# A change to a kernel

A Trainium2 kernel in raw Bass. Each change is traced through the code before it is run; then its result is given, and at the end why.

## The inputs

From the reference program:

~~~python
kernel_name = 'mk_vit_tower_d4_tok_img256_r4_88068c'
~~~

The reference program's inputs, by name, type and shape:

~~~text
x: float32 [128, 64, 64, 1]
L0_tok_p_w: float32 [32, 3]
L0_tok_p_b: float32 [32]
L0_tok_fw: float32 [4, 2, 32, 32, 12, 12, 2]
L0_tok_w1_w: float32 [4, 32, 32]
L0_tok_w1_b: float32 [4, 32]
L0_tok_w2_w: float32 [4, 32, 32]
L0_tok_w2_b: float32 [4, 32]
L0_tok_q1_w: float32 [4, 32]
L0_tok_q1_b: float32 [4]
L0_tok_q2_w: float32 [1, 4]
L0_tok_q2_b: float32 [1]
L0_attn_q_weight: float32 [64, 64]
L0_ffn_gate_w: float32 [64, 8]
L0_ffn_gate_b: float32 [8]
L0_ffn_w1: float32 [8, 64, 256]
L0_ffn_b1: float32 [8, 256]
L0_ffn_w2: float32 [8, 256, 64]
L0_ffn_b2: float32 [8, 64]
L1_attn_wqv_w: float32 [1536, 64]
L1_attn_wqv_b: float32 [1536]
L1_attn_wk: float32 [8, 64]
L1_attn_fanin_w: float32 [64, 64]
L1_attn_fanin_b: float32 [64]
L1_ffn_router_w: float32 [8, 64]
L1_ffn_w1: float32 [8, 64, 64]
L1_ffn_b1: float32 [8, 64]
L1_ffn_w2: float32 [8, 64, 64]
L1_ffn_b2: float32 [8, 64]
L2_attn_Wqkv: float32 [192, 64]
L2_attn_ln1_g: float32 [64]
L2_attn_ln1_b: float32 [64]
L2_attn_W1: float32 [64, 64]
L2_attn_b1: float32 [64]
L2_attn_W2: float32 [64, 64]
L2_attn_b2: float32 [64]
L2_attn_ln2_g: float32 [64]
L2_attn_ln2_b: float32 [64]
L2_ffn_Wr: float32 [64, 8]
L2_ffn_br: float32 [8]
L2_ffn_W1: float32 [8, 64, 128]
L2_ffn_b1: float32 [8, 128]
L2_ffn_W2: float32 [8, 128, 64]
L2_ffn_b2: float32 [8, 64]
L2_ffn_gamma: float32 [64]
L2_ffn_beta: float32 [64]
L3_attn_w_norm1: float32 [64]
L3_attn_w_qkv: float32 [64, 192]
L3_attn_w_out: float32 [64, 64]
L3_attn_b_out: float32 [64]
L3_attn_w_norm2: float32 [64]
L3_ffn_W_gat: float32 [64, 16]
L3_ffn_att_src: float32 [4, 4]
L3_ffn_att_dst: float32 [4, 4]
L3_ffn_b_gat: float32 [16]
L3_ffn_ln_gamma: float32 [16]
L3_ffn_ln_beta: float32 [16]
L3_ffn_W1: float32 [4, 64, 128]
L3_ffn_b1: float32 [4, 128]
L3_ffn_W2: float32 [4, 128, 64]
L3_ffn_b2: float32 [4, 64]
L3_ffn_edge_index: int32 [2, 262144]
~~~

## The kernel

This version passes the check below. Parts that the changes do not touch are left out, as marked.

~~~python
import numpy as np
from contextlib import ExitStack, contextmanager
import concourse.bass as bass
from concourse import mybir
F32 = mybir.dt.float32
I32 = mybir.dt.int32
BF16 = mybir.dt.bfloat16
ALU = mybir.AluOpType
ACT = mybir.ActivationFunctionType
AX = mybir.AxisListType.X
P = 128
NB = 128
S = 64
D = 64
TILES = NB * S // P
IT = 16
STEPS = TILES // IT
GT = 4
G = IT // GT
class Tower:
    def __init__(self, nc, ctx):
        self.nc = nc
        self.ctx = ctx
        self.bank = [ctx.enter_context(nc.psum_tensor(f"bank{i}", [P, 512], F32)) for i in range(8)]
# ... lines 25 to 29 left out
        self.ident, self.ones, self.upto, self.before, self.iota = c["ident"], c["ones"], c["upto"], c["before"], c["iota"]
# ... lines 31 to 34 left out
    def sb(self, name, shape, dt=F32, ctx=None):
        n = self.built[name] = self.built.get(name, 0) + 1
        return (ctx or self.ctx).enter_context(self.nc.sbuf_tensor(name if n == 1 else f"{name}_{n}", list(shape), dt))
    def sem(self, name):
        if name not in self.sems:
            self.sems[name] = self.ctx.enter_context(self.nc.semaphore(name))
        return self.sems[name]
    @contextmanager
    def stage(self, *names):
        nc = self.nc
        own = [n for n in names if n not in self.sems]
        held = self.ctx.enter_context(ExitStack())
        for n in own:
            self.sems[n] = held.enter_context(nc.semaphore(n))
# ... lines 49 to 60 left out
class Chain:
    def __init__(self, eng, sem):
        self.eng, self.sem, self.n = eng, sem, 0
    def link(self, ins):
        self.n += 1
        ins.then_inc(self.sem, 1)
        self.eng.wait_ge(self.sem, self.n)
def bc(ap, n):
    return ap.unsqueeze(2).broadcast_to([ap.shape[0], ap.shape[1], n])
LAYERS, CH, M1, M2 = 4, 32, 12, 12
KX, KYG, KQ = 2 * M1, 3, 4
GI = 32
# ... lines 73 to 171 left out
def fno_prelude(t, d, f):
    nc = t.nc
    NM = KYG * KX * 2
# ... lines 175 to 177 left out
        sb = lambda name, shape: t.sb("fp_" + name, shape, ctx=ctx)
        raw = sb("raw", [P, 2, NM * CH])
        turned = sb("turned", [P, 2, NM * CH])
# ... lines 181 to 262 left out
            def _(act):
                for l in range(LAYERS):
                    if l >= 2:
                        act.wait_ge(kept[l % 2], 16 * 2 * KQ * (l // 2))
                    act.wait_ge(fold_turned, NW * (l + 1))
                    plain = turned[:, l % 2, :].rearrange("p (m r c) -> p m r c", r=2, c=CH)
                    cross = crossed[:, l % 2, :].rearrange("p (m r c) -> p m r c", r=2, c=CH)
                    act.activation(cross[:, :, 0, :], plain[:, :, 1, :], ACT.Copy, scale=-1.0)
                    act.activation(cross[:, :, 1, :], plain[:, :, 0, :], ACT.Copy).then_inc(fold_crossed, 1)
class Fno:
    def __init__(self, t, ctx, d):
        sb = lambda name, shape: t.sb("f_" + name, shape, ctx=ctx)
# ... lines 275 to 285 left out
def fno(t, d, ranks):
# ... lines 287 to 290 left out
    NM = KYG * KX * 2
    NF = NM * GI // 512
    ORDER = [kg * 3 + k8 for k8 in range(3) for kg in range(3)]
    with ExitStack() as ctx:
# ... lines 295 to 297 left out
        sb = lambda name, shape, dt=F32: t.sb("f_" + name, shape, dt, ctx=ctx)
# ... lines 299 to 322 left out
        with t.stage(*names) as (block, g_loaded, x0_done, x0_moved, x1_done, x1_moved, lift_done, lift_moved, q0_done, q0_moved,
# ... lines 324 to 473 left out
                def turn(u):
                    pe.wait_ge(x_moved, 6 * u + 6)
                    for n in range(16):
                        kq, c2 = n // 4, n % 4
                        i = u * 16 + n
                        if i >= 4:
                            pe.wait_ge(t_moved, i - 3)
                        for c1 in range(4):
                            last = pe.transpose(t.bank[4 + n % 4][0:96, c1 * 96:(c1 + 1) * 96], vv[0:96, kq, c2 * 4 + c1, :], t.ident[0:96, 0:96])
                        last.then_inc(t_done, 1)
# ... lines 484 to 662 left out
            def _(v):
                c = Chain(v, own)
                def rank_part(n):
# ... lines 666 to 675 left out
                    lo, hi = rank_items(n)
# ... lines 677 to 688 left out
                for u in range(UNITS):
                    gi = u // LAYERS
                    for ch in range(CHUNKS):
# ... lines 692 to 695 left out
                        for hf in range(2):
                            q = qa[:, hf, ch * 512:(ch + 1) * 512]
                            last = v.tensor_tensor(q, q, t.bank[4 + hf][:, :], ALU.add)
                        last.then_inc(q_added, 1)
                    if not last_of(u):
                        for pos in range(NF):
# ... lines 702 to 705 left out
                            if pos == 0:
                                c.link(add)
                                dc = spec[0:CH, 0, 0, 0, :]
# ... lines 709 to 826 stand in the diff
    c.link(v.tensor_reduce(key, val, AX, ALU.max))
    c.link(v.tensor_tensor(pick, val, bc(key, e), ALU.is_equal))
    c.link(v.tensor_tensor(pick, pick, order, ALU.mult))
    c.link(v.tensor_reduce(tmp, pick, AX, ALU.max))
    c.link(v.tensor_tensor(pick, pick, bc(tmp, e), ALU.is_equal))
# ... lines 832 to 909 left out
        self.mean = t.sb("e2_mean", [D + 1, P], ctx=ctx)
# ... lines 911 to 993 left out
def experts(t, name, make_gate, E, F, act_fn, w1, b1, w2, b2, pick, base, finish, gain=None, shift=None, beside=None):
# ... lines 995 to 1001 left out
        sb = lambda n, shape: t.sb(f"{name}_{n}", shape, ctx=ctx)
        x = sb("x", [P, IT, 2, D])
        sq = sb("sq", [P, IT, D])
        mean, var = sb("mean", [P, IT]), sb("var", [P, IT])
        xt = sb("xt", [P, TILES * P])
# ... lines 1007 to 1023 left out
                    def _(sp):
                        scatter.fetch_all(sp, loaded)
# ... lines 1026 to 1277 left out
CT, CG = 8, 2
NC8 = TILES // CT
# ... lines 1280 to 1282 left out
        sb = lambda n, shape: t.sb(f"{name}_{n}", shape, ctx=ctx)
# ... lines 1284 to 1287 left out
        self.sq = sb("sq", [P, cs, CT, D])
        self.mean, self.var = sb("mean", [P, cs, CT]), sb("var", [P, cs, CT])
        self.xt = sb("xt", [D, 2, CT * P])
        self.low_q, self.ex_q = sb("low_q", [P, 512]), sb("ex_q", [P, 512])
        self.low_k, self.ex_k = sb("low_k", [P, CG, GT, D]), sb("ex_k", [P, CG, GT, D])
        self.qt = sb("qt", [P, 2, 512])
# ... lines 1294 to 1298 left out
def l2_attention(t, wq, wkv, g1, b1, w1, w2, g2, b2):
    nc = t.nc
    with ExitStack() as ctx:
        f = FlowBuffers(t, ctx, "a2", 3, 3)
        ft = t.sb("a2_ft", [D + 1, CT * P], ctx=ctx)
        x, y, z, c_, sq, mean, var = f.x, f.y, f.z, f.c, f.sq, f.mean, f.var
        chunk_of = lambda i: t.h[:, i * CT:(i + 1) * CT, :]
        has = lambda i: 0 <= i < NC8
# ... lines 1307 to 1310 left out
        q_bank, kv_bank, sum_bank, o_bank, t_bank, d_bank = t.bank[0], t.bank[1:3], t.bank[3], t.bank[4:6], t.bank[6], t.bank[7]
        with t.stage("z") as (block, zero):
            @block.vector
            def _(v):
                v.memset(f.yt[D:D + 1, :], 1.0)
                v.memset(ft[D:D + 1, :], 1.0)
                v.memset(f.va[:, :, :, D:D + 1], 1.0)
        names = ["own", "q_mm", "kv_mm", "sum_done", "out_done", "turn_done", "dense_done", "ex_q_done", "ex_k_done", "va_moved", "squared", "std_ready", "turn_moved",
                 "low_q_done", "low_k_done", "q_ready", "k_ready", "centred", "var_ready", "x_ready", "y_ready", "r_ready", "o_used", "d_used"]
        with t.stage(*names) as (block, own, q_mm, kv_mm, sum_done, out_done, turn_done, dense_done, ex_q_done, ex_k_done, va_moved, squared, std_ready, turn_moved,
                                 low_q_done, low_k_done, q_ready, k_ready, centred, var_ready, x_ready, y_ready, r_ready, o_used, d_used):
            @block.tensor
            def _(pe):
                def turn(src, ring, i, g, n):
                    if n >= 1:
                        pe.wait_ge(turn_moved, n)
                    for j in range(GT):
                        last = pe.transpose(t_bank[0:D, j * P:(j + 1) * P], src[:, i % ring, g * GT + j, :], t.ident[:, :])
                    last.then_inc(turn_done, 1)
# ... lines 1330 to 1346 left out
                def sums(i, g):
# ... lines 1348 to 1352 left out
                    for j in range(GT):
                        for hf in range(2):
                            rows = slice(hf * S, hf * S + S)
                            last = pe.matmul(sum_bank[rows, j * (D + 1):(j + 1) * (D + 1)], f.k[rows, i % 2, g * GT + j, :], f.va[rows, i % 2, g * GT + j, :], start=True, stop=True, skip_group_check=True)
                    last.then_inc(sum_done, 1)
                def outs(i, g):
# ... lines 1359 to 1363 left out
                    for j in range(GT):
                        for hf in range(2):
                            rows = slice(hf * S, hf * S + S)
# ... lines 1367 to 1369 left out
                def hidden(i, g, n):
                    pe.wait_ge(turn_moved, n)
                    pe.matmul(t_bank[0:D, :], w1, f.yt[:, g * 512:(g + 1) * 512], start=True, stop=True).then_inc(turn_done, 1)
                def dense(i, n):
# ... lines 1374 to 1376 left out
                    for j in range(CT):
                        last = pe.matmul(d_bank[:, j * D:(j + 1) * D], ft[:, j * P:(j + 1) * P], w2, start=True, stop=True)
                    last.then_inc(dense_done, 1)
                for s in range(-1, NC8 + 1):
                    n, m = turns_before(s), turns_of(s)
                    if has(s):
# ... lines 1383 to 1393 stand in the diff
                    if has(s + 1):
# ... lines 1395 to 1403 stand in the diff
            @block.scalar
            def _(act):
                for s in range(-1, NC8 + 2):
                    n, m = turns_before(s), turns_of(s)
                    if has(s):
# ... lines 1409 to 1413 left out
                        for g in range(CG):
                            if s >= 2:
                                act.wait_ge(sum_done, CG * (s - 2) + g + 1)
                            act.activation(f.va[:, s % 2, g * GT:(g + 1) * GT, 0:D], kv_bank[g][:, :].rearrange("p (j c) -> p j c", c=P)[:, :, D:2 * D], ACT.Copy).then_inc(va_moved, 1)
                    for k, slot in enumerate(slots(s)):
                        act.wait_ge(centred, squares_by(s - 1) + k + 1)
                        src = (x[:, (s + 1) % 3], y[:, (s - 1) % 2], c_[:])[slot]
                        act.activation(sq[:, slot], src, ACT.Square).then_inc(squared, 1)
                    lo, hi = slots(s)[0], slots(s)[-1] + 1
# ... lines 1423 to 1430 left out
                    if has(s - 1):
# ... lines 1432 to 1434 left out
                        for g in range(CG):
# ... lines 1436 to 1438 left out
                            act.activation(ft[0:D, g * 512:(g + 1) * 512], t_bank[0:D, :], ACT.Gelu).then_inc(turn_moved, 1)
            @block.vector
            def _(v):
                c = Chain(v, own)
                mask = t.heads[:].unsqueeze(1).broadcast_to([P, GT, D])
                mask8 = t.heads[:].rearrange("p (h e) -> p h e", e=HEADS8)[:, :, 0].unsqueeze(1).broadcast_to([P, GT, HEADS8])
                wide = lambda g: g.unsqueeze(1).broadcast_to([P, CT, D])
                key_part = lambda g: kv_bank[g][:, :].rearrange("p (j c) -> p j c", c=P)[:, :, 0:D]
                def lows(i):
                    v.wait_ge(q_mm, i + 1)
                    v.tensor_scalar(f.low_q[:], q_bank[:, :], 0.0, None, ALU.min).then_inc(low_q_done, 1)
                    for g in range(CG):
                        v.wait_ge(kv_mm, CG * i + g + 1)
                        v.tensor_scalar(f.low_k[:, g], key_part(g), 0.0, None, ALU.min).then_inc(low_k_done, 1)
                def finish_q(i):
                    v.wait_ge(ex_q_done, i + 1)
# ... lines 1455 to 1460 stand in the diff
                    v.wait_ge(sum_done, n + 1)
                    if n >= CG:
                        v.wait_ge(out_done, n - CG + 1)
                    got = sum_bank[:, 0:GT * (D + 1)].rearrange("p (j c) -> p j c", c=D + 1)
                    v.tensor_tensor(f.r[:, g, :, 0:D], got[:, :, 0:D], mask, ALU.mult)
                    v.tensor_tensor(f.r[:, g, :, D:D + HEADS8], got[:, :, D:D + 1].broadcast_to([P, GT, HEADS8]), mask8, ALU.mult).then_inc(r_ready, 1)
                def divide(i, g):
                    v.wait_ge(out_done, CG * i + g + 1)
                    o = o_bank[g][:, 0:GT * (D + HEADS8)].rearrange("p (j c) -> p j c", c=D + HEADS8)
                    den = f.den[:, g]
                    c.link(v.tensor_scalar(den, o[:, :, D:D + HEADS8], 1e-6, None, ALU.add))
                    c.link(v.reciprocal(den, den))
                    dst = z[:, i % 3, g * GT:(g + 1) * GT, :].rearrange("p j (h e) -> p j h e", e=HEADS8)
                    c.link(v.tensor_tensor(dst, o[:, :, 0:D].rearrange("p j (h e) -> p j h e", e=HEADS8), den.unsqueeze(3).broadcast_to([P, GT, HEADS8, HEADS8]), ALU.mult))
                    v.sem_inc(o_used, 1)
                def add_dense(i):
                    v.wait_ge(dense_done, i + 1)
                    c.link(v.tensor_tensor(z[:, i % 3], d_bank[:, :].rearrange("p (j d) -> p j d", d=D), y[:, i % 2], ALU.add))
                    v.sem_inc(d_used, 1)
                for s in range(-1, NC8 + 2):
                    a, b, d = s + 1, s - 1, s - 2
                    lo, hi = slots(s)[0], slots(s)[-1] + 1
                    if has(s):
                        lows(s)
                    if has(a):
                        c.link(v.tensor_reduce(mean[:, 0], chunk_of(a), AX, ALU.add))
# ... lines 1487 to 1535 stand in the diff
        f = FlowBuffers(t, ctx, "a3", 2, 2)
        small = t.sb("a3_small", [P, 3, CT], ctx=ctx)
        x, y, z, c_, sq, mean, var = f.x, f.y, f.z, f.c, f.sq, f.mean, f.var
        ms, std, both = small[:, 0, :], small[:, 1, :], small[:, 2, :]
        chunk_of = lambda i: t.h[:, i * CT:(i + 1) * CT, :]
        has = lambda i: 0 <= i < NC8
        squares_by = lambda s: min(s + 2, NC8) + min(max(s, 0), NC8)
        turns_before = lambda s: 2 * min(max(s + 1, 0), NC8) + 2 * min(max(s, 0), NC8)
        turns_of = lambda s: turns_before(s) + (2 if has(s + 1) else 0)
        q_bank, kv_bank, sum_bank, o_bank, t_bank, d_bank = t.bank[0], t.bank[1:3], t.bank[3], t.bank[4:6], t.bank[6], t.bank[7]
        with t.stage("z") as (block, zero):
            @block.vector
            def _(v):
                v.memset(f.yt[D:D + 1, :], 1.0)
                v.memset(f.va[:, :, :, D:D + 1], 1.0)
        names = ["own", "q_mm", "kv_mm", "sum_done", "out_done", "turn_done", "dense_done", "ex_q_done", "ex_k_done", "va_moved", "squared", "std_ready", "rms_ready", "turn_moved",
                 "low_q_done", "low_k_done", "q_ready", "k_ready", "centred", "var_ready", "ms_ready", "y_ready", "r_ready", "o_used", "d_used"]
        with t.stage(*names) as (block, own, q_mm, kv_mm, sum_done, out_done, turn_done, dense_done, ex_q_done, ex_k_done, va_moved, squared, std_ready, rms_ready, turn_moved,
                                 low_q_done, low_k_done, q_ready, k_ready, centred, var_ready, ms_ready, y_ready, r_ready, o_used, d_used):
            @block.tensor
            def _(pe):
                def turn(src, i, g, n):
                    if n >= 1:
                        pe.wait_ge(turn_moved, n)
                    for j in range(GT):
                        last = pe.transpose(t_bank[0:D, j * P:(j + 1) * P], src[:, i % 2, g * GT + j, :], t.ident[:, :])
                    last.then_inc(turn_done, 1)
# ... lines 1563 to 1579 left out
                def sums(i, g):
# ... lines 1581 to 1585 left out
                    for j in range(GT):
                        for hf in range(2):
                            rows = slice(hf * S, hf * S + S)
                            last = pe.matmul(sum_bank[rows, j * (D + 1):(j + 1) * (D + 1)], f.k[rows, i % 2, g * GT + j, :], f.va[rows, i % 2, g * GT + j, :], start=True, stop=True, skip_group_check=True)
                    last.then_inc(sum_done, 1)
                def outs(i, g):
# ... lines 1592 to 1594 left out
                    if n >= CG:
                        pe.wait_ge(o_used, n - CG + 1)
                    for j in range(GT):
                        for hf in range(2):
                            rows = slice(hf * S, hf * S + S)
                            at = (g * GT + j) * S
                            last = pe.matmul(o_bank[g][rows, j * (D + HEADS8):(j + 1) * (D + HEADS8)], f.qt[rows, i % 2, at:at + S], f.r[rows, g, j, :], start=True, stop=True, skip_group_check=True)
                    last.then_inc(out_done, 1)
                def dense(i, n):
# ... lines 1604 to 1606 left out
                    for j in range(CT):
                        last = pe.matmul(d_bank[:, j * D:(j + 1) * D], f.yt[:, j * P:(j + 1) * P], wo, start=True, stop=True)
                    last.then_inc(dense_done, 1)
# ... lines 1610 to 1629 stand in the diff
                for s in range(-1, NC8 + 1):
                    n, m = turns_before(s), turns_of(s)
                    lo, hi = (0 if has(s + 1) else 1), (2 if has(s - 1) else 1)
                    if has(s):
# ... lines 1634 to 1638 left out
                        for g in range(CG):
                            if s >= 2:
                                act.wait_ge(sum_done, CG * (s - 2) + g + 1)
                            act.activation(f.va[:, s % 2, g * GT:(g + 1) * GT, 0:D], kv_bank[g][:, :].rearrange("p (j c) -> p j c", c=P)[:, :, D:2 * D], ACT.Copy).then_inc(va_moved, 1)
                    if has(s + 1):
                        act.wait_ge(centred, s + 2)
                        act.activation(sq[:, 0], x[:, (s + 1) % 3], ACT.Square).then_inc(squared, 1)
# ... lines 1646 to 1658 left out
                    if has(s):
                        for g in range(CG):
# ... lines 1661 to 1663 left out
                            act.activation(f.yt[0:D, g * 512:(g + 1) * 512], t_bank[0:D, :], ACT.Copy).then_inc(turn_moved, 1)
            @block.vector
            def _(v):
# ... lines 1667 to 1669 left out
                wide = lambda g: g.unsqueeze(1).broadcast_to([P, CT, D])
                key_part = lambda g: kv_bank[g][:, :].rearrange("p (j c) -> p j c", c=P)[:, :, 0:D]
                def lows(i):
                    v.wait_ge(q_mm, i + 1)
                    v.tensor_scalar(f.low_q[:], q_bank[:, :], 0.0, None, ALU.min).then_inc(low_q_done, 1)
# ... lines 1675 to 1677 left out
                def finish_q(i):
                    v.wait_ge(ex_q_done, i + 1)
# ... lines 1680 to 1685 stand in the diff
                    v.wait_ge(sum_done, n + 1)
                    if n >= CG:
                        v.wait_ge(out_done, n - CG + 1)
                    got = sum_bank[:, 0:GT * (D + 1)].rearrange("p (j c) -> p j c", c=D + 1)
                    v.tensor_tensor(f.r[:, g, :, 0:D], got[:, :, 0:D], mask, ALU.mult)
                    v.tensor_tensor(f.r[:, g, :, D:D + HEADS8], got[:, :, D:D + 1].broadcast_to([P, GT, HEADS8]), mask8, ALU.mult).then_inc(r_ready, 1)
                def divide(i, g):
                    v.wait_ge(out_done, CG * i + g + 1)
                    o = o_bank[g][:, 0:GT * (D + HEADS8)].rearrange("p (j c) -> p j c", c=D + HEADS8)
                    den = f.den[:, g]
                    c.link(v.tensor_scalar(den, o[:, :, D:D + HEADS8], 1e-6, None, ALU.add))
                    c.link(v.reciprocal(den, den))
                    dst = z[:, i % 2, g * GT:(g + 1) * GT, :].rearrange("p j (h e) -> p j h e", e=HEADS8)
                    v.tensor_tensor(dst, o[:, :, 0:D].rearrange("p j (h e) -> p j h e", e=HEADS8), den.unsqueeze(3).broadcast_to([P, GT, HEADS8, HEADS8]), ALU.mult).then_inc(o_used, 1)
                for s in range(-1, NC8 + 1):
                    a, d = s + 1, s - 1
                    lo, hi = (0 if has(a) else 1), (2 if has(d) else 1)
# ... lines 1703 to 1729 left out
                    v.wait_ge(std_ready, s + 2)
# ... lines 1731 to 1736 left out
                    if has(s):
                        masked(s, 0)
                    if has(a):
                        v.wait_ge(rms_ready, a + 1)
                        c.link(v.reciprocal(std, both))
                        if a >= 2:
                            v.wait_ge(turn_done, turns_of(a - 3))
# ... lines 1744 to 1758 stand in the diff
THIRD_SENDS = 296
ACT_SLOTS = 2
STEP_SENDS = 4
def l1_attention(t, wq, wk, wvf, wvb, fan, fan_b, by_row):
# ... lines 1763 to 1767 left out
    with ExitStack() as ctx:
        sb = lambda name, shape: t.sb("a1_" + name, shape, ctx=ctx)
        x = sb("x", [P, GP, 2, D])
        sq = sb("sq", [P, GP, D])
        mean = sb("mean", [P, GP])
        var = sb("var", [P, GP])
        xt = sb("xt", [D + 1, 2, GP, P])
# ... lines 1775 to 1790 left out
        sums, den_b, turn_b, q_b, any_b, out_b = t.bank[0:2], t.bank[2], t.bank[3], t.bank[4:6], t.bank[6], t.bank[7]
# ... lines 1792 to 1798 left out
            def _(v):
                v.memset(xt[D:D + 1, :, :, :], 1.0)
                v.memset(xq[D:D + 1, :, :, :], 1.0)
# ... lines 1802 to 1805 left out
            def _(p):
                for k in range(TILES):
                    p.wait_ge(top_done, V16 * k + 1)
                    by_row.send_some(p, FIRST_SENDS + k * TILE_SENDS, TILE_SENDS, sent[k % SENDS])
                for one in sent:
                    p.wait_ge(one, 16 * TILE_SENDS * TILES // SENDS)
# ... lines 1812 to 1839 left out
                def add(g):
                    v.wait_ge(fan_done, g + 1)
                    hg = t.h[:, g * GP:(g + 1) * GP, :]
                    v.tensor_tensor(hg, hg, any_b[:, :].rearrange("p (k d) -> p k d", d=D), ALU.add).then_inc(h_added, 1)
# ... lines 1844 to 1926 left out
                def values(k):
                    act.wait_ge(vf_done, k + 1)
                    if k >= 2:
                        act.wait_ge(out_done, k - 1)
                    for m in range(2):
                        last = act.activation(vf[:, k % 2, :, m, :], any_b[:, :].rearrange("p (h w) -> p h w", w=D), ACT.Copy, scale=t.of_image[:, m:m + 1])
                    last.then_inc(vf_moved, 1)
# ... lines 1934 to 1944 left out
                def outs(k):
                    act.wait_ge(out_done, k + 1)
                    if k >= 2 * GP and k % GP == 0:
                        act.wait_ge(y_ready, k // GP - 1)
                    act.activation(ot[:, k // GP % 2, k % GP, :], out_b[:, k % 2 * S:k % 2 * S + S], ACT.Copy).then_inc(o_moved, 1)
# ... lines 1950 to 2046 left out
                def values(k):
                    pe.wait_ge(xt_moved, k // 4 + 1)
                    take_any((vf_moved, k + 1))
                    pe.matmul(any_b[:, :], xq[:, k // GP % 2, k % GP, :], wvf, start=True, stop=True).then_inc(vf_done, 1)
# ... lines 2051 to 2056 left out
                def turn(k):
                    pe.wait_ge(a_done, k + 1)
                    if k >= 1:
                        pe.wait_ge(at_moved, k)
                    for n in range(4):
                        last = pe.transpose(turn_b[:, n * P:(n + 1) * P], a[:, k % 2, 2 * n:2 * n + 2, :].rearrange("p e s -> p (e s)"), t.ident[:, :])
                    last.then_inc(turn_done, 1)
# ... lines 2064 to 2120 left out
CHUNKS_E = LISTED // (P * RUN)
ROWS = LISTED // RUN
HD, EX = 4, 4
# ... lines 2124 to 2130 stand in the diff
TB = HD * EX + 2 * HD
def clear_pool_dma(p, sem):
    p.dma_reset(range(sem.num, sem.num + 1))
    p.sem_clear(sem)
class Scatter:
    def __init__(self, t, ctx, name, n, place, edges, dst):
        self.n, self.place, self.edges, self.dst = n, place, edges, dst
        self.idx = t.sb(name + "_idx", [P, n], I32, ctx=ctx)
        self.rows = t.sb(name + "_rows", [P, n, 2], I32, ctx=ctx)
    def fetch(self, sp, step, loaded):
        sp.dma_start(self.idx[:], self.place[:, bass.ds(step * self.n, self.n)]).then_inc(loaded, 16)
        sp.dma_start(self.rows[:], self.edges[:, bass.ds(step * self.n, self.n), :]).then_inc(loaded, 16)
    def fetch_all(self, sp, loaded):
        sp.dma_start(self.idx[:], self.place).then_inc(loaded, 16)
        sp.dma_start(self.rows[:], self.edges).then_inc(loaded, 16)
# ... lines 2146 to 2177 left out
    lo = start + sum(per[m % 4] for m in range(origin, n))
# ... lines 2179 to 2181 left out
        sb = lambda name, shape, dt=F32: t.sb("r_" + name, shape, dt, ctx=ctx)
# ... lines 2183 to 2185 left out
        self.edges, self.dst = d["listed"], d["sorted1"]
# ... lines 2187 to 2194 left out
        self.rows = sb("rows", [P, 2, QC, 2], I32)
        self.hist = sb("hist", [P, P])
        self.base = sb("base", [P, P])
# ... lines 2198 to 2201 left out
        below, total, base = self.t.bank[4][:, 0:bins], self.t.bank[5][:, 0:bins], self.base[:, 0:bins]
# ... lines 2203 to 2223 left out
        sb = lambda name, shape, dt=F32: t.sb("s_" + name, shape, dt, ctx=ctx)
# ... lines 2225 to 2230 left out
            def _(sp):
                sp.dma_start(edges[:], d["edges"]).then_inc(loaded, 16)
                sp.wait_ge(clamped, 1)
                sp.dma_start(d["listed"], edges[:]).then_inc(sent, 16)
                sp.dma_start(d["sorted2"][0:1, :], minus[:]).then_inc(sent, 16)
                sp.wait_ge(sent, 32)
# ... lines 2237 to 2278 left out
        sb = lambda name, shape, dt=F32: t.sb("gt_" + name, shape, dt, ctx=ctx)
# ... lines 2280 to 2286 left out
        xt = sb("xt", [D, 2, IT * P])
# ... lines 2288 to 2307 left out
            def _(p):
                found.ask(p, where_in, asked)
# ... lines 2310 to 2398 left out
def graph_attention(t, d, start, wg, att_src, att_dst, b_gat, gamma, beta, scores):
    nc = t.nc
    NEG = -1e30
    with ExitStack() as outer:
        tail3 = t.sb("g_tail3", [P, 3, 20], ctx=outer)
        sb = lambda name, shape, dt=F32: t.sb("g_" + name, shape, dt, ctx=outer)
# ... lines 2405 to 2594 left out
        with ExitStack() as ctx:
            sb = lambda name, shape, dt=F32: t.sb("k_" + name, shape, dt, ctx=ctx)
            HALF = NODES // 2
# ... lines 2598 to 2609 left out
            sc_all = sb("sc", [P, TILES, ST + 1])
# ... lines 2611 to 2614 left out
            tmp = sb("tmp", [P, TILES, HD, EX])
# ... lines 2616 to 2622 left out
                def _(sp):
                    for half in range(2):
                        if half:
                            sp.wait_ge(picked, 1)
                        for dst, off in ((x0, 0), (x1, 1)):
                            lo = half * HALF + off
                            sp.dma_start(dst[:], d["starts"][lo:lo + HALF].unsqueeze(0).broadcast_to([P, HALF])).then_inc(loaded, 16)
                    sp.wait_ge(loaded, 64)
                @block.gpsimd
                def _(p):
                    p.wait_ge(staged, 1)
                    for k in range(TILES):
                        p.indirect_dma_start(out=se[:, k].rearrange("p h f -> p (h f)"), out_offset=None, in_=d["states"], in_offset=bass.IndirectOffsetOnAxis(ap=end[:, k:k + 1], axis=0)).then_inc(gathered, 16)
                    p.wait_ge(gathered, 16 * TILES)
# ... lines 2637 to 2773 left out
    E, _, F = w1.shape
# ... lines 2775 to 2778 left out
    E, F, _ = w2.shape
# ... lines 2780 to 2830 left out
        def _(sp):
            for dst, src in pairs:
                sp.dma_start(dst[:], src).then_inc(loaded, 16)
            sp.wait_ge(loaded, 16 * len(pairs))
# ... lines 2835 to 2842 left out
        for name, shape, dt in (("listed", [P, COLS, 2], I32), ("sorted1", [LISTED, 2], I32), ("sorted2", [LISTED + 1, 2], I32),
                                ("place1", [LISTED], I32), ("place2", [LISTED, 1], I32), ("starts", [NODES + 1], I32),
                                ("table", [NODES, TB], F32), ("states", [LISTED, ST], F32), ("carries", [ROWS + 1, ST], F32),
                                ("near", [CHUNKS_E * TURNED * P], F32)):
# ... lines 2847 to 2852 left out
        t.n_mean = t.sb("n_mean", [P, IT])
        t.n_var = t.sb("n_var", [P, IT])
        t.n_tmp = t.sb("n_tmp", [P, IT, D])
# ... lines 2856 to 2877 left out
            def _(sp):
                sp.dma_start(out, t.h[:]).then_inc(sent, 16)
                sp.wait_ge(sent, 16)
# ... lines 2881 to 2901 left out
~~~

## The check

Each version is built for the chip and then run in the instruction-level simulator with its race detector on. The run must end, and the outputs must be finite and agree with the reference within bounds. A version can fail by a data race, a semaphore race, a deadlock, NaN or inf, wrong values, a read of memory that it has not written, or a refusal by the build. The simulator fills memory that was never written with NaN and refuses most reads of bytes that still belong to an earlier tile. The race detector takes semaphore waits and drains, with what follows from them, as order. Queue order serves between TensorE's matmuls and transposes, except in the row-tile case below; on another engine it does not order a compute instruction's write after an earlier compute instruction's read, whatever the distance. It also counts as data races, when nothing orders them, two engines on one PSUM bank and 32-partition quadrant, reads included; two matmuls from different row tiles of one tiling mode into one bank and quadrant; and two Pool instructions in which different Q7 cores both read or both write the same 16 partitions, the cores being counted from each operand's start partition. A wait on an engine's compute instruction covers its earlier compute instructions. Most reads of SBUF or PSUM bytes last written under another tensor's name are refused, padding included.

## Change 1, to the kernel above

~~~diff
--- before.py
+++ after.py
@@ -709,118 +709,102 @@
                                 add = v.tensor_scalar(dc, dc, f.b2e[:, u % LAYERS:u % LAYERS + 1], None, ALU.add)
                             add.then_inc(spec_added, 1)
         return f.h
-def norm_stage(t, src, dst, eps, centre=True, gain=None, shift=None, add_src=False):
-    nc, n = t.nc, src.shape[1]
-    mean, var, tmp = t.n_mean[:, 0:n], t.n_var[:, 0:n], t.n_tmp[:, 0:n, :]
-    with t.stage("own", "centred", "squared", "var_ready", "std_ready") as (block, own, centred, squared, var_ready, std_ready):
-        base = dst if centre else src
-        @block.vector
-        def _(v):
-            c = Chain(v, own)
-            if centre:
-                c.link(v.tensor_reduce(mean, src, AX, ALU.add))
-                c.link(v.tensor_scalar(mean, mean, -1.0 / D, None, ALU.mult))
-                v.tensor_tensor(dst, src, bc(mean, D), ALU.add).then_inc(centred, 1)
-            v.wait_ge(squared, 1)
-            c.link(v.tensor_reduce(var, tmp, AX, ALU.add))
-            v.tensor_scalar(var, var, 1.0 / D, eps, ALU.mult, ALU.add).then_inc(var_ready, 1)
-            v.wait_ge(std_ready, 1)
-            c.link(v.reciprocal(mean, var))
-            c.link(v.tensor_tensor(dst, base, bc(mean, D), ALU.mult))
-            if gain is not None:
-                c.link(v.tensor_tensor(dst, dst, gain.unsqueeze(1).broadcast_to([P, n, D]), ALU.mult))
-            if shift is not None:
-                c.link(v.tensor_tensor(dst, dst, shift.unsqueeze(1).broadcast_to([P, n, D]), ALU.add))
-            if add_src:
-                c.link(v.tensor_tensor(dst, dst, src, ALU.add))
-        @block.scalar
-        def _(act):
-            if centre:
-                act.wait_ge(centred, 1)
-            act.activation(tmp, base, ACT.Square).then_inc(squared, 1)
-            act.wait_ge(var_ready, 1)
-            act.activation(var, var, ACT.Sqrt).then_inc(std_ready, 1)
-def turn_stage(t, src, dst):
-    nc = t.nc
-    with t.stage("turned", "moved") as (block, turned, moved):
-        G = src.shape[1] // GT
-        @block.tensor
-        def _(pe):
-            for g in range(G):
-                if g >= 2:
-                    pe.wait_ge(moved, g - 1)
-                for k in range(GT):
-                    last = pe.transpose(t.bank[g % 2][0:D, k * P:(k + 1) * P], src[:, g * GT + k, :], t.ident[:, :])
-                last.then_inc(turned, 1)
-        @block.scalar
-        def _(act):
-            for g in range(G):
-                act.wait_ge(turned, g + 1)
-                act.activation(dst[0:D, g * 512:(g + 1) * 512], t.bank[g % 2][0:D, :], ACT.Copy).then_inc(moved, 1)
 def l0_attention(t, q_w):
     nc = t.nc
+    CT, CG = 8, 2
+    NC8 = TILES // CT
     with ExitStack() as ctx:
-        x = t.sb("a0_x", [P, IT, D], ctx=ctx)
-        xt = t.sb("a0_xt", [D + 1, IT * P], ctx=ctx)
-        qt = t.sb("a0_qt", [D, 2, 512], ctx=ctx)
-        att = t.sb("a0_att", [P, 2, GT, P], ctx=ctx)
-        with t.stage("z") as (block, z):
+        sb = lambda n, shape: t.sb("a0_" + n, shape, ctx=ctx)
+        x = sb("x", [P, 3, CT, D])
+        sq = sb("sq", [P, CT, D])
+        mean, var = sb("mean", [P, CT]), sb("var", [P, CT])
+        xt = sb("xt", [D, 2, CT * P])
+        qt = sb("qt", [D, 2, CT * P])
+        att = sb("att", [P, 2, CT, S])
+        chunk_of = lambda i: t.h[:, i * CT:(i + 1) * CT, :]
+        has = lambda i: 0 <= i < NC8
+        q_bank, s_bank, v_bank, t_bank = t.bank[0:2], t.bank[2], t.bank[3], t.bank[4:6]
+        with t.stage("own", "centred", "squared", "var_ready", "std_ready", "x_ready", "turned", "moved", "q_done", "q_moved", "s_done", "a_ready", "v_done", "h_added") as \
+                (block, own, centred, squared, var_ready, std_ready, x_ready, turned, moved, q_done, q_moved, s_done, a_ready, v_done, h_added):
+            @block.tensor
+            def _(pe):
+                for s in range(-1, NC8):
+                    if has(s):
+                        pe.wait_ge(q_moved, CG * (s + 1))
+                        if s >= 1:
+                            pe.wait_ge(a_ready, s)
+                        for j in range(CT):
+                            for hf in range(2):
+                                tok = slice(j * P + hf * S, j * P + hf * S + S)
+                                last = pe.matmul(s_bank[hf * S:hf * S + S, j * S:(j + 1) * S], xt[:, s % 2, tok], qt[:, s % 2, tok], start=True, stop=True, skip_group_check=True)
+                        last.then_inc(s_done, 1)
+                    if has(s + 1):
+                        pe.wait_ge(x_ready, s + 2)
+                        for g in range(CG):
+                            if has(s):
+                                pe.wait_ge(moved, CG * s + g + 1)
+                            for j in range(GT):
+                                last = pe.transpose(t_bank[g][0:D, j * P:(j + 1) * P], x[:, (s + 1) % 3, g * GT + j, :], t.ident[:, :])
+                            last.then_inc(turned, 1)
+                    if has(s):
+                        pe.wait_ge(a_ready, s + 1)
+                        if s >= 1:
+                            pe.wait_ge(h_added, s)
+                        for j in range(CT):
+                            for hf in range(2):
+                                rows = slice(hf * S, hf * S + S)
+                                last = pe.matmul(v_bank[rows, j * D:(j + 1) * D], att[rows, s % 2, j, :], x[rows, s % 3, j, :], start=True, stop=True, skip_group_check=True)
+                        last.then_inc(v_done, 1)
+                    if has(s + 1):
+                        for g in range(CG):
+                            pe.wait_ge(moved, CG * (s + 1) + g + 1)
+                            if has(s):
+                                pe.wait_ge(q_moved, CG * s + g + 1)
+                            pe.matmul(q_bank[g][0:D, :], q_w, xt[:, (s + 1) % 2, g * 512:(g + 1) * 512], start=True, stop=True).then_inc(q_done, 1)
+            @block.scalar
+            def _(act):
+                for s in range(-1, NC8):
+                    if has(s + 1):
+                        act.wait_ge(centred, s + 2)
+                        act.activation(sq[:], x[:, (s + 1) % 3], ACT.Square).then_inc(squared, 1)
+                    if has(s):
+                        act.wait_ge(s_done, s + 1)
+                        if s >= 2:
+                            act.wait_ge(v_done, s - 1)
+                        act.activation(att[:, s % 2], s_bank[:, :].rearrange("p (j t) -> p j t", t=S), ACT.Sigmoid).then_inc(a_ready, 1)
+                    if has(s + 1):
+                        act.wait_ge(var_ready, s + 2)
+                        act.activation(var[:], var[:], ACT.Sqrt).then_inc(std_ready, 1)
+                        for g in range(CG):
+                            act.wait_ge(turned, CG * (s + 1) + g + 1)
+                            if s >= 1:
+                                act.wait_ge(s_done, s)
+                            act.activation(xt[:, (s + 1) % 2, g * 512:(g + 1) * 512], t_bank[g][0:D, :], ACT.Copy).then_inc(moved, 1)
             @block.vector
             def _(v):
-                v.memset(att[:], 0.0)
-        with nc.Fori(0, STEPS) as it:
-            h = t.h[:, bass.ds(it * IT, IT), :]
-            norm_stage(t, h, x[:], 1e-5)
-            turn_stage(t, x, xt)
-            with t.stage("q_done", "q_moved", "s_done", "a_ready", "v_done", "h_added") as (block, q_done, q_moved, s_done, a_ready, v_done, h_added):
-                @block.tensor
-                def _(pe):
-                    def values(g):
-                        pe.wait_ge(a_ready, g + 1)
-                        if g >= 2:
-                            pe.wait_ge(h_added, g - 1)
-                        for k in range(GT):
-                            last = pe.matmul(t.bank[4 + g % 2][:, k * D:(k + 1) * D], att[:, g % 2, k, :], x[:, g * GT + k, :], start=True, stop=True)
-                        last.then_inc(v_done, 1)
-                    for g in range(G):
-                        if g >= 2:
-                            pe.wait_ge(q_moved, g - 1)
-                        pe.matmul(t.bank[g % 2][0:D, :], q_w, xt[0:D, g * 512:(g + 1) * 512], start=True, stop=True).then_inc(q_done, 1)
-                        pe.wait_ge(q_moved, g + 1)
-                        if g >= 2:
-                            pe.wait_ge(a_ready, g - 1)
-                        for k in range(GT):
-                            tok = slice(g * 512 + k * P, g * 512 + (k + 1) * P)
-                            last = pe.matmul(t.bank[2 + g % 2][:, k * P:(k + 1) * P], xt[0:D, tok], qt[:, g % 2, k * P:(k + 1) * P], start=True, stop=True)
-                        last.then_inc(s_done, 1)
-                        if g >= 1:
-                            values(g - 1)
-                    values(G - 1)
-                @block.scalar
-                def _(act):
-                    for g in range(G):
-                        if g >= 2:
-                            act.wait_ge(v_done, g - 1)
-                        act.wait_ge(s_done, g + 1)
-                        for hf in range(2):
-                            r = slice(hf * S, hf * S + S)
-                            sc = t.bank[2 + g % 2][r, :].rearrange("p (k c) -> p k c", c=P)[:, :, r]
-                            last = act.activation(att[r, g % 2, :, r], sc, ACT.Sigmoid)
-                        last.then_inc(a_ready, 1)
-                @block.vector
-                def _(v):
-                    def add(g):
-                        v.wait_ge(v_done, g + 1)
-                        hg = t.h[:, bass.ds(it * IT + g * GT, GT), :]
-                        v.tensor_tensor(hg, hg, t.bank[4 + g % 2][:, 0:GT * D].rearrange("p (k d) -> p k d", d=D), ALU.add).then_inc(h_added, 1)
-                    for g in range(G):
-                        v.wait_ge(q_done, g + 1)
-                        if g >= 2:
-                            v.wait_ge(s_done, g - 1)
-                        v.tensor_copy(qt[:, g % 2, :], t.bank[g % 2][0:D, :]).then_inc(q_moved, 1)
-                        if g >= 1:
-                            add(g - 1)
-                    add(G - 1)
+                c = Chain(v, own)
+                for s in range(-1, NC8 + 1):
+                    a, d = s + 1, s - 1
+                    if has(s):
+                        for g in range(CG):
+                            v.wait_ge(q_done, CG * s + g + 1)
+                            if s >= 2:
+                                v.wait_ge(s_done, s - 1)
+                            v.tensor_copy(qt[:, s % 2, g * 512:(g + 1) * 512], q_bank[g][0:D, :]).then_inc(q_moved, 1)
+                    if has(a):
+                        c.link(v.tensor_reduce(mean[:], chunk_of(a), AX, ALU.add))
+                        c.link(v.tensor_scalar(mean[:], mean[:], -1.0 / D, None, ALU.mult))
+                        v.tensor_tensor(x[:, a % 3], chunk_of(a), bc(mean[:], D), ALU.add).then_inc(centred, 1)
+                    if has(d):
+                        v.wait_ge(v_done, d + 1)
+                        v.tensor_tensor(chunk_of(d), chunk_of(d), v_bank[:, :].rearrange("p (j d) -> p j d", d=D), ALU.add).then_inc(h_added, 1)
+                    if has(a):
+                        v.wait_ge(squared, a + 1)
+                        c.link(v.tensor_reduce(var[:], sq[:], AX, ALU.add))
+                        v.tensor_scalar(var[:], var[:], 1.0 / D, 1e-5, ALU.mult, ALU.add).then_inc(var_ready, 1)
+                        v.wait_ge(std_ready, a + 1)
+                        c.link(v.reciprocal(mean[:], var[:]))
+                        v.tensor_tensor(x[:, a % 3], x[:, a % 3], bc(mean[:], D), ALU.mult).then_inc(x_ready, 1)
 def pick_first_of(c, v, t, val, key, pick, tmp, e):
     n = val.shape[1]
     order = t.falling[:, 0:e].unsqueeze(1).broadcast_to([P, n, e])
@@ -1383,11 +1367,14 @@
                         sums(s, 0)
                     if has(s + 1):
                         pe.wait_ge(x_ready, s + 2)
-                        for g in range(CG):
-                            turn(x, 3, s + 1, g, n + g)
+                        turn(x, 3, s + 1, 0, n)
                     if has(s):
                         outs(s, 0)
                         sums(s, 1)
+                    if has(s + 1):
+                        turn(x, 3, s + 1, 1, n + 1)
+                    if has(s):
+                        outs(s, 1)
                     if has(s - 1):
                         pe.wait_ge(y_ready, s)
                         turn(y, 2, s - 1, 0, m)
@@ -1395,9 +1382,6 @@
                         features(s + 1)
                     if has(s - 1):
                         turn(y, 2, s - 1, 1, m + 1)
-                    if has(s):
-                        outs(s, 1)
-                    if has(s - 1):
                         for g in range(CG):
                             hidden(s - 1, g, m + 2 + g)
                         dense(s - 1, m + 4)
@@ -1455,6 +1439,7 @@
                     v.scalar_tensor_tensor(f.qt[:, i % 2, :], q_bank[:, :], 0.0, f.ex_q[:], ALU.max, ALU.add).then_inc(q_ready, 1)
                 def finish_k(i, g):
                     v.wait_ge(ex_k_done, CG * i + g + 1)
+                    v.wait_ge(va_moved, CG * i + g + 1)
                     v.scalar_tensor_tensor(f.k[:, i % 2, g * GT:(g + 1) * GT, :], key_part(g), 0.0, f.ex_k[:, g], ALU.max, ALU.add).then_inc(k_ready, 1)
                 def masked(i, g):
                     n = CG * i + g
@@ -1487,49 +1472,53 @@
                     if has(b):
                         c.link(v.tensor_tensor(z[:, b % 3], z[:, b % 3], x[:, b % 3], ALU.add))
                         c.link(v.tensor_reduce(mean[:, 1], z[:, b % 3], AX, ALU.add))
-                    if has(d):
-                        add_dense(d)
-                        c.link(v.tensor_reduce(mean[:, 2], z[:, d % 3], AX, ALU.add))
-                    c.link(v.tensor_scalar(mean[:, lo:hi, :], mean[:, lo:hi, :], -1.0 / D, None, ALU.mult))
+                    if lo < 2:
+                        c.link(v.tensor_scalar(mean[:, lo:min(hi, 2), :], mean[:, lo:min(hi, 2), :], -1.0 / D, None, ALU.mult))
                     if has(a):
                         if a >= 3:
                             v.wait_ge(turn_done, turns_of(a - 3 - 1))
                         v.tensor_tensor(x[:, a % 3], chunk_of(a), bc(mean[:, 0], D), ALU.add).then_inc(centred, 1)
                     if has(b):
                         v.tensor_tensor(y[:, b % 2], z[:, b % 3], bc(mean[:, 1], D), ALU.add).then_inc(centred, 1)
+                    if has(s):
+                        finish_q(s)
                     if has(d):
+                        add_dense(d)
+                        c.link(v.tensor_reduce(mean[:, 2], z[:, d % 3], AX, ALU.add))
+                        c.link(v.tensor_scalar(mean[:, 2], mean[:, 2], -1.0 / D, None, ALU.mult))
                         v.tensor_tensor(c_[:], z[:, d % 3], bc(mean[:, 2], D), ALU.add).then_inc(centred, 1)
                     if has(s):
-                        finish_q(s)
+                        finish_k(s, 0)
                     for k, slot in enumerate(slots(s)):
                         v.wait_ge(squared, squares_by(s - 1) + k + 1)
                         last = v.tensor_reduce(var[:, slot], sq[:, slot], AX, ALU.add)
                     c.link(last)
                     v.tensor_scalar(var[:, lo:hi, :], var[:, lo:hi, :], 1.0 / D, 1e-5, ALU.mult, ALU.add).then_inc(var_ready, 1)
                     if has(s):
-                        for g in range(CG):
-                            finish_k(s, g)
+                        finish_k(s, 1)
                     v.wait_ge(std_ready, s + 2)
                     c.link(v.reciprocal(mean[:, lo:hi, :], var[:, lo:hi, :]))
                     if has(a):
                         v.tensor_tensor(x[:, a % 3], x[:, a % 3], bc(mean[:, 0], D), ALU.mult).then_inc(x_ready, 1)
+                    if has(s):
+                        masked(s, 0)
                     if has(b):
                         yb = y[:, b % 2]
                         c.link(v.tensor_tensor(yb, yb, bc(mean[:, 1], D), ALU.mult))
                         c.link(v.tensor_tensor(yb, yb, wide(g1), ALU.mult))
                         c.link(v.tensor_tensor(yb, yb, wide(b1), ALU.add))
                         v.sem_inc(y_ready, 1)
-                    if has(s):
-                        masked(s, 0)
                     if has(d):
                         c.link(v.tensor_tensor(c_[:], c_[:], bc(mean[:, 2], D), ALU.mult))
+                    if has(s):
+                        masked(s, 1)
+                        divide(s, 0)
+                    if has(d):
                         c.link(v.tensor_tensor(c_[:], c_[:], wide(g2), ALU.mult))
                         c.link(v.tensor_tensor(c_[:], c_[:], wide(b2), ALU.add))
                         c.link(v.tensor_tensor(chunk_of(d), chunk_of(d), c_[:], ALU.add))
                     if has(s):
-                        masked(s, 1)
-                        for g in range(CG):
-                            divide(s, g)
+                        divide(s, 1)
 def l3_attention(t, n1, wq, wkv, wo, n2):
     nc = t.nc
     with ExitStack() as ctx:
@@ -1610,20 +1599,24 @@
                 for s in range(-1, NC8):
                     n, m = turns_before(s), turns_of(s)
                     if has(s):
-                        for g in range(CG):
-                            sums(s, g)
-                            if g == 0:
-                                outs(s, 0)
+                        sums(s, 0)
+                        outs(s, 0)
+                        sums(s, 1)
                     if has(s + 1):
                         pe.wait_ge(y_ready, s + 2)
-                        for g in range(CG):
-                            turn(y, s + 1, g, n + g)
+                        turn(y, s + 1, 0, n)
+                    if has(s):
+                        outs(s, 1)
+                    if has(s + 1):
+                        turn(y, s + 1, 1, n + 1)
+                    if has(s):
+                        pe.wait_ge(o_used, CG * s + 1)
+                        turn(z, s, 0, m)
+                    if has(s + 1):
                         features(s + 1)
                     if has(s):
-                        outs(s, 1)
-                        for g in range(CG):
-                            pe.wait_ge(o_used, CG * s + g + 1)
-                            turn(z, s, g, m + g)
+                        pe.wait_ge(o_used, CG * s + 2)
+                        turn(z, s, 1, m + 1)
                         dense(s, m + 2)
             @block.scalar
             def _(act):
@@ -1680,6 +1673,7 @@
                     v.scalar_tensor_tensor(f.qt[:, i % 2, :], q_bank[:, :], 0.0, f.ex_q[:], ALU.max, ALU.add).then_inc(q_ready, 1)
                 def finish_k(i, g):
                     v.wait_ge(ex_k_done, CG * i + g + 1)
+                    v.wait_ge(va_moved, CG * i + g + 1)
                     v.scalar_tensor_tensor(f.k[:, i % 2, g * GT:(g + 1) * GT, :], key_part(g), 0.0, f.ex_k[:, g], ALU.max, ALU.add).then_inc(k_ready, 1)
                 def masked(i, g):
                     n = CG * i + g
@@ -1744,15 +1738,16 @@
                         c.link(v.tensor_tensor(y[:, a % 2], x[:, a % 3], bc(std, D), ALU.mult))
                         c.link(v.tensor_tensor(y[:, a % 2], y[:, a % 2], wide(n1), ALU.mult))
                         v.sem_inc(y_ready, 1)
+                    if has(s):
+                        masked(s, 1)
+                        divide(s, 0)
                     if has(d):
                         c.link(v.tensor_tensor(c_[:], z[:, d % 2], bc(mean[:, 1], D), ALU.mult))
                         c.link(v.tensor_tensor(c_[:], c_[:], wide(n2), ALU.mult))
                         c.link(v.tensor_tensor(c_[:], c_[:], z[:, d % 2], ALU.add))
                         c.link(v.tensor_tensor(chunk_of(d), chunk_of(d), c_[:], ALU.add))
                     if has(s):
-                        masked(s, 1)
-                        for g in range(CG):
-                            divide(s, g)
+                        divide(s, 1)
 TILE_SENDS = 18
 FIRST_SENDS = 440
 SECOND_SENDS = 224
@@ -2124,7 +2119,7 @@
 NEAR = 4
 FAR = TILES // NEAR
 PICK_COLS = 4
-PICKS = 7
+PICKS = 6
 TURNED = PICKS * PICK_COLS
 ASKED = RUN - TURNED
 ST = HD * (EX + 2)
~~~

### Trace

1. Hunks in order.
 - `norm_stage` and `turn_stage` are removed. `l0_attention` is rewritten from a `Fori` of stages into one pipelined stage over NC8 = 64/8 = 8 chunks. It uses banks 0-1 (q), 2 (scores), 3 (values), 4-5 (turns); x has ring 3, while xt, qt and att have ring 2.
 - l2 PE: the order of x turns, `outs` and y turns changes.
 - l2 `finish_k` and l3 `finish_k`: an added wait on `va_moved`.
 - l2 vector: the scale of `mean[:, 2]` is split off, and `finish_q`, `add_dense`, `finish_k`, `masked` and `divide` move.
 - l3 PE: `outs(s, 1)`, the z turns and `features` move.
 - l3 vector: `masked(s, 1)` and `divide(s, 0)` move before the c_ chain.
 - `PICKS` goes from 7 to 6, so `TURNED` goes from 28 to 24 and `ASKED` grows by 4.

2. l0 shapes. Scores: lhsT `xt[:, s % 2, tok]` is [64, 64] and rhs is qt [64, 64], into `s_bank[hf*S:hf*S+S, j*S:(j+1)*S]`; 8*64 = 512 columns fill one bank. Values contract over `att[rows]`, `x[rows]` into `v_bank[rows]`. The old att held the same (x token, q token) blocks on a zeroed diagonal layout, so the mathematics agrees. Row tiles at 0 and 64 write bank 3 in quadrants 0-1 and 2-3 respectively, never sharing a quadrant. Every matmul has `start=True` and is a one-matmul group. The Trainium skill's PSUM page says `first_mm` clears bits, not data, so neighbouring columns survive.

3. l0 progress by hand.
 - s=-1: vector posts `centred` 1; ACT squares and posts `squared` 1; vector posts `var_ready` 1; ACT `std_ready` 1; vector `x_ready` 1. PE turns (`turned` 1, 2), ACT moves (`moved` 1, 2), PE posts `q_done` 1, 2.
 - s=0: vector copies q (`q_moved` 2), then `centred` 2. PE scores give `s_done` 1. ACT squares chunk 1, then Sigmoid (`a_ready` 1), then Sqrt; `x_ready` reaches 2, and PE turns 3, 4. Values wait `a_ready` 1 and give `v_done` 1. q of chunk 1 waits `moved` 3, 4.
 - s=3: values wait `h_added` 3, which vector posts in its trip 3 for d=2 after `v_done` 3 from PE trip 2. ACT's Sigmoid wants `s_done` 4, which wants `q_moved` 8, vector's first act of trip 3.
 - s=7: no next chunk; vector trip 8 waits `v_done` 8 and adds. No cycle appears.

4. l0 SBUF reuse.
 - `x[:, a % 3]`: chunk a-3 = s-2 was last read by values(s-2); vector waited `v_done` s-1 in trip s-1. Closed.
 - xt: ACT writes slot (s+1)%2 after `s_done`, which covers the scores and the earlier q matmul of chunk s-1.
 - qt: vector waits `s_done` s-1 before overwriting chunk s-2.
 - att: ACT waits `v_done` s-1.
 - sq: ACT's next Square waits `centred`, issued after the linked reduce of the former sq.

5. Is `mean` overwritten under a read on the vector queue, where order does not count? The last multiply, `...bc(mean[:], D), ALU.mult).then_inc(x_ready, 1)`, is not linked, and the next trip's `tensor_reduce(mean[:], ...)` writes mean. Between them stands `v.wait_ge(q_done, CG * s + g + 1)` for the same chunk: `q_done` follows `moved`, `turned` and PE's `x_ready` wait, so that multiply is complete. Likewise the centring read precedes the reciprocal's write by way of `squared`, since ACT waited `centred`. Both close.

6. l0 banks. t_bank[g] is rewritten after `moved` CG*s+g+1; q_bank[g] after `q_moved` CG*s+g+1; s_bank after `a_ready` s; v_bank after `h_added` s. Two engines share no bank without a wait. Each read area (0:64 of q and t, all of s and v) is fully written first. Buffers go from 20 KiB to about 28 KiB and are freed on exit; the growth is small. Whether another left-out line calls `norm_stage` or `turn_stage` cannot be seen.

7. l2 PE. Turn indices stay n, n+1, m, m+1, m+2, m+3 in issue order, so `turn_moved` keeps its meaning. Can `outs(s, 1)`, now before the y turns, hang? It needs masked(s, 1). Vector reaches that after `y_ready`, without needing a y turn, gelu or dense of trip s. `sum_done` 2s+2 comes from `sums(s, 1)`, issued earlier. `divide(s, 0)` needs `outs(s, 0)`, also earlier. `add_dense(s-2)` needs dense from PE trip s-1. No cycle is found.

8. l2 `finish_k` earlier. Does vector read kv_bank[g] while ACT reads it in the va copy? The former place after `squared` implied ACT's copies were over; `finish_k(s, 0)` now precedes those waits. The added `v.wait_ge(va_moved, CG * i + g + 1)` orders it exactly, and ACT issues va before its squares, so it cannot block. f.k's old reader, sums(s-2), is covered because masked(s-1, 1) waited `sum_done` 2s.

9. l2 means. At s=-1 and 0, lo:hi = 0:1; at 1, 0:2; at the middle, 0:3; at 7 and 8, 1:3; at 9, 2:3, where `if lo < 2` skips. `mean[:, 2]` is reduced and scaled in linked steps before use. The `centred` order stays x, y, c, matching ACT's slots. Writing `y[:, b % 2]` before `add_dense(d)` is safe: d and b have opposite parity. The former tenant s-3 was added, with its `dense_done` waited, in trip s-1.

10. l2 z and r. `divide(s, 0)` writes z[s%3]; c_ already took z[d%3], a different slot. `masked` keeps its `out_done` waits for f.r. sum_bank is still handed over in the order masked 0, then masked 1. Closed.

11. l3. Vector posts `y_ready`, then masked(s, 1); PE has issued `sums(s, 1)` before waiting `y_ready`. `turn(z, s, 0, m)` waits `o_used` 2s+1, posted by divide(s, 0), which needs only `outs(s, 0)`. z1 waits 2s+2, posted by divide(s, 1) after `outs(s, 1)`. Turn order stays y0, y1, z0, z1. The c_ chain reads z[(s-1)%2] while divide writes z[s%2]; the old tenant's c_ reads were linked in trip s-1. ACT's z-move waits are left out and unchanged.

12. `PICKS = 6`. `TURNED` and `ASKED` derive from it, and the `near` buffer is sized by `TURNED`. The users are left out; no printed constant contradicts 24.

13. Weighing: no fault follows from the printed lines. The riskiest new access is the earlier `finish_k(s, 0)` read of kv_bank against ACT's va copy, closed by the `va_moved` wait. Next is the unlinked `mean` reuse in l0, closed by `q_done`. Remaining doubt lies in unseen users of `PICKS` and of the removed helpers. The forecast is a pass.

Verdict before the run: it passes the check (chance of passing: 82 in 100).

### Result

The version passed the check. It also gave the right result on a Trainium2 chip.

## Why change 1 passed

A near version failed with a data race:

~~~text
PsumBankConflict: PSUM bank conflict (core 0): DVE READ(bank1) and the earlier Activation READ(bank1) both use PSUM bank 1, partitions 0-31, and nothing orders them: the earlier instruction is Activation instruction #8746 and engine DVE is only synchronized with Activation instructions through #8744.
Prior Instruction I-70829 : ACT Activation out=[dt.float32@a2_va_set:[[1040, 128], [65, 4], [1, 64]]] in=[dt.float32@bank1_set+64:[[512, 128], [128, 4], [1, 64]], 0, 1, 0] func=ActivationFunctionType.Copy  update:S[va_moved]++1
[cut]
~~~

From that version to this one:

~~~diff
--- before.py
+++ after.py
@@ -1440,4 +1440,5 @@
                 def finish_k(i, g):
                     v.wait_ge(ex_k_done, CG * i + g + 1)
+                    v.wait_ge(va_moved, CG * i + g + 1)
                     v.scalar_tensor_tensor(f.k[:, i % 2, g * GT:(g + 1) * GT, :], key_part(g), 0.0, f.ex_k[:, g], ALU.max, ALU.add).then_inc(k_ready, 1)
                 def masked(i, g):
@@ -1673,4 +1674,5 @@
                 def finish_k(i, g):
                     v.wait_ge(ex_k_done, CG * i + g + 1)
+                    v.wait_ge(va_moved, CG * i + g + 1)
                     v.scalar_tensor_tensor(f.k[:, i % 2, g * GT:(g + 1) * GT, :], key_part(g), 0.0, f.ex_k[:, g], ALU.max, ALU.add).then_inc(k_ready, 1)
                 def masked(i, g):
~~~

The riskiest place is layer 2, where `finish_k(s, 0)` now runs before the loop over `v.wait_ge(squared, ...)`. Formerly those waits stood in front of it. ACT issues its `f.va` copies before its squares, and by the check a wait on a compute instruction covers that engine's earlier compute instructions, so `squared` also covered the copies.

Moved forward, `finish_k` has `ex_k_done`, which does not cover the value copy. Both engines then read one bank: `key_part(g)` takes columns 0:D of each 128-column block of `kv_bank[g]`, and ACT takes `D:2 * D`. Disjoint columns do not help, since the check counts two engines on one bank and quadrant, reads included.

The added `v.wait_ge(va_moved, CG * i + g + 1)` restores the order, one count per `g`. It cannot hang, because ACT's copy needs only earlier work.

The near version lacks this line. Its message names an ACT copy from bank1, which is `kv_bank[0]`, into `a2_va`, and a DVE read of bank1, which the repair, a wait added in `finish_k` alone, shows to be `finish_k(s, 0)`. DVE was synchronized only through ACT #8744 while the copy is #8746.

The rule comes from the check and the message. The Trainium skill's PSUM page measures the same ScalarE-read with VectorE-read collision on trn2; the near version on a chip is not run.

The trace in hindsight. The forecast was right. Step 8 decided it: it saw that "`finish_k(s, 0)` now precedes those waits" and that the added `va_moved` wait orders the two reads of `kv_bank[g]`; step 13 ranked that access first. Step 6 left callers of the removed helpers open, step 7's deadlock check and step 11 partly rested on waits that are left out, and step 12 could not see the users of `PICKS`. The pass settles these doubts for the checked run. The chip run, with the right result, is evidence for the chip on its own.

To carry over. When a Vector read of a PSUM bank is moved ahead of a wait that also covered ScalarE's read of that bank, check that a wait that covers that ScalarE instruction still stands before it, even where the columns differ and both only read.
